# A change to a kernel

A Trainium2 kernel in raw Bass. Each change is traced through the code before it is run; then its result is given, and at the end why.

## The inputs

From the reference program:

~~~python
kernel_name = 'mk_gps_d2_gnn_r16_f355c3'
~~~

The reference program's inputs, by name, type and shape:

~~~text
x: float32 [625, 768]
src: int32 [10000]
dst: int32 [10000]
edge_type_3: int32 [10000]
node_type_3: int32 [625]
L0_gnn_node_emb: float32 [3, 128]
L0_gnn_w_rel1: float32 [3, 896, 896]
L0_gnn_w_root1: float32 [896, 896]
L0_gnn_b1: float32 [896]
L0_gnn_w_rel2: float32 [3, 896, 768]
L0_gnn_w_root2: float32 [896, 768]
L0_gnn_b2: float32 [768]
L0_gnn_w_rel3: float32 [3, 768, 768]
L0_gnn_w_root3: float32 [768, 768]
L0_gnn_b3: float32 [768]
L0_mix_W_qkv: float32 [768, 2304]
L0_mix_b_qkv: float32 [2304]
L0_mix_W_proj: float32 [768, 768]
L0_mix_b_proj: float32 [768]
L0_mix_random_features: float32 [256, 64]
L0_ffn_w_fc: float32 [192, 768]
L0_ffn_b_fc: float32 [192]
L0_ffn_w_proj: float32 [768, 192]
L0_ffn_b_proj: float32 [768]
L0_ffn_alpha_e: float32 [3]
L0_ffn_alpha_r: float32 [3]
L1_gnn_W: float32 [768, 768]
L1_gnn_b: float32 [768]
L1_mix_W_qkv: float32 [768, 2304]
L1_mix_W_proj: float32 [768, 768]
L1_mix_b_proj: float32 [768]
L1_mix_gamma: float32 [768]
L1_mix_beta: float32 [768]
L1_mix_random_features: float32 [256, 64]
L1_ffn_Wg_s: float32 [1, 768, 1536]
L1_ffn_Wu_s: float32 [1, 768, 1536]
L1_ffn_Wd_s: float32 [1, 1536, 768]
L1_ffn_Wg_r: float32 [8, 768, 1536]
L1_ffn_Wu_r: float32 [8, 768, 1536]
L1_ffn_Wd_r: float32 [8, 1536, 768]
L1_ffn_W_router: float32 [768, 8]
L1_ffn_expert_bias: float32 [8]
~~~

## The kernel

This version passes the check below. Parts that the changes do not touch are left out, as marked.

~~~python
from contextlib import ExitStack
import numpy as np
import concourse.bass as bass
from concourse import mybir
F32 = mybir.dt.float32
F32R = mybir.dt.float32r
BF16 = mybir.dt.bfloat16
F16 = mybir.dt.float16
I32 = mybir.dt.int32
U32 = mybir.dt.uint32
ALU = mybir.AluOpType
ACT = mybir.ActivationFunctionType
AX = mybir.AxisListType
P = 128
NODES = 625
TT = (NODES + P - 1) // P
TS = [min(P, NODES - P * t) for t in range(TT)]
ROWS = [(t, 0, P) for t in range(TT - 1)] + [(TT - 1, 0, 112), (TT - 1, 112, TS[TT - 1])]
HN = 314
NT = 2 * HN
D = 768
KD = D // P
# ... lines 23 to 28 left out
RELS = 3
# ... lines 30 to 39 left out
WE_MIX, WE_GNN, WE_MOE = KD * 256, K1 * 256, KD * 384
RING_SLOTS = 2
# ... lines 42 to 46 left out
        self.raw = k.sb("ring_raw", [P, RING_SLOTS, WE_GNN], F32)
        self.hi = k.sb("ring_hi", [P, RING_SLOTS, WE_GNN], F32R)
        self.lo = k.sb("ring_lo", [P, RING_SLOTS, WE_GNN], F32R)
        self.loaded = [k.lasting_sem(f"ring_loaded{i}") for i in range(RING_SLOTS)]
# ... lines 51 to 55 left out
class Stream:
    def __init__(self, ring, chunks):
        self.ring, self.chunks, self.base = ring, chunks, len(ring.parts)
        ring.parts += [len(parts) for _, _, parts in chunks]
        self.freed = {}
        self.next = None
    def split(self, n):
        return self.ring.lo_done, self.base + n + 1
    def views(self, n):
        kt, cols, _ = self.chunks[n]
        slot = (self.base + n) % RING_SLOTS
        return [b[:, slot, 0:kt * cols].rearrange("p (k c) -> p k c", c=cols) for b in (self.ring.hi, self.ring.lo)]
def load_chunk(sp, st, n):
    g, ring = st.base + n, st.ring
    kt, cols, parts = st.chunks[n]
    if g >= RING_SLOTS:
        sp.wait_ge(ring.lo_done, g - RING_SLOTS + 1)
    dst = ring.raw[:, g % RING_SLOTS, 0:kt * cols].rearrange("p (k c) -> p k c", c=cols)
    for c0, c1, src in parts:
        sp.dma_start(dst[:, :, c0:c1], src).then_inc(ring.loaded[g % RING_SLOTS], 16)
def split_chunk(pool, st, n):
    g, ring = st.base + n, st.ring
    size = st.chunks[n][0] * st.chunks[n][1]
    raw, hi, lo = [b[:, g % RING_SLOTS, 0:size] for b in (ring.raw, ring.hi, ring.lo)]
# ... lines 80 to 86 left out
def stream_loads(sp, st):
    for n in range(RING_SLOTS, len(st.chunks)):
        load_chunk(sp, st, n)
    if st.next:
        preload(sp, st.next)
# ... lines 92 to 97 left out
    g, ring = st.base + n, st.ring
# ... lines 99 to 101 left out
def ring_low(dve, st, n):
    if n == len(st.chunks):
        return ring_low(dve, st.next, 0)
    g, ring = st.base + n, st.ring
    size = st.chunks[n][0] * st.chunks[n][1]
    raw, hi, lo = [b[:, g % RING_SLOTS, 0:size] for b in (ring.raw, ring.hi, ring.lo)]
    dve.wait_ge(ring.hi_done, g + 1)
    dve.tensor_tensor(lo, raw, hi.bitcast(F32), ALU.subtract).then_inc(ring.lo_done, 1)
# ... lines 110 to 112 left out
V_CHUNK = (0, 1, 3)
# ... lines 114 to 122 left out
def square_chunks(w):
    return [one_chunk(w, 256, c * 256) for c in range(D // 256)]
# ... lines 125 to 130 left out
def split_product(pe, out, lhs, rhs, first, last):
    for i, (a, b) in enumerate(((0, 0), (0, 1), (1, 0))):
        mm = pe.matmul(out, lhs[a], rhs[b], start=(first and i == 0), stop=(last and i == 2))
    return mm
# ... lines 135 to 142 left out
def feature_major(t):
    return t[:].rearrange("p t d -> p (t d)")[:, 0:KD * NT].rearrange("p (j n) -> p j n", n=NT)
# ... lines 145 to 154 left out
    ts = TS[t]
    for j in range(KD):
        bank = k.banks[2 * (t % 2) + j // 4]
        mm = pe.transpose(bank[:, (j % 4) * P:(j % 4) * P + ts], src[0:ts, j * P:(j + 1) * P], k.ident[0:ts, 0:ts])
# ... lines 159 to 162 left out
        src = k.banks[2 * (t % 2) + b][:, 0:(j1 - j0) * P].rearrange("p (j n) -> p j n", n=P)[:, :, 0:TS[t]]
# ... lines 164 to 167 left out
        src = k.banks[2 * (t % 2) + b][:, 0:(j1 - j0) * P].rearrange("p (j n) -> p j n", n=P)[:, :, 0:TS[t]]
        ins = dve.tensor_tensor(dst[:, j0:j1, 1, t * P:t * P + TS[t]], src,
                                dst[:, j0:j1, 0, t * P:t * P + TS[t]].bitcast(F32), ALU.subtract)
    ins.then_inc(lo_done, 1)
def norm_stats(dve, link, k, src, mean_var):
    for t in range(TT):
        ts = TS[t]
        for h in range(2):
            ins = dve.bn_stats(k.bn[0:ts, t, h, :], src[0:ts, t, h * 384:(h + 1) * 384])
        link(ins)
        dve.bn_aggr(mean_var[0:ts, t, :], k.bn[0:ts, t, :, :].rearrange("p h s -> p (h s)"))
# ... lines 179 to 185 left out
        block = ctx.enter_context(k.nc.Block())
        @block.gpsimd
        def _(pool):
            k.clear_last(pool)
# ... lines 190 to 204 left out
        def _(act):
            act.wait_ge(s["var_ready"], 1)
            act.activation(k.root[:], k.ve[:], ACT.Sqrt).then_inc(s["root_ready"], 1)
            for t in range(TT):
                to_feature_major_act(act, k, k.xt, t, s["turned"], s["hi_done"])
        @block.tensor
        def _(pe):
            for t in range(TT):
                pe.wait_ge(s["xn_ready"], t + 1)
                if t >= 2:
                    pe.wait_ge(s["lo_done"], t - 1)
                turn_tile(pe, k, xn[:, t % slots, :], t).then_inc(s["turned"], 1)
def rsqrt_of_var(dve, link, k, s):
    link(dve.tensor_copy(k.ve[:, 0:1], k.mv[:, 0, 1:2]))
    link(dve.tensor_scalar(k.ve[:], k.mv[:, :, 1], EPS, None, ALU.add))
    rsqrt_of_ve(dve, link, k, s)
def rsqrt_of_ve(dve, link, k, s):
    dve.tensor_copy(k.tmp5[:], k.ve[:]).then_inc(s["var_ready"], 1)
    dve.wait_ge(s["root_ready"], 1)
    link(dve.reciprocal(k.rstd[:], k.root[:]))
    link(dve.tensor_tensor(k.tmp5[:], k.rstd[:], k.rstd[:], ALU.mult))
    link(dve.tensor_tensor(k.tmp5[:], k.tmp5[:], k.ve[:], ALU.mult))
    link(dve.tensor_scalar(k.tmp5[:], k.tmp5[:], -0.5, 1.5, ALU.mult, ALU.add))
    link(dve.tensor_tensor(k.rstd[:], k.rstd[:], k.tmp5[:], ALU.mult))
def phase_attend(k, name, second, b_qkv, rf):
    FUNC = ACT.Exp if second else ACT.Relu
    KV_SCALE = 1.0 / MF if second else 1.0 / (DH * MF)
    with ExitStack() as ctx:
        k.begin(ctx)
        st = k.streams[name]
# ... lines 235 to 242 left out
        at_f = feature_major(k.a)
# ... lines 244 to 255 left out
            k.x_dram = k.nc.dram_tensor("x_dram", (NODES, D), F32).ap()
# ... lines 257 to 266 left out
        block = ctx.enter_context(k.nc.Block())
# ... lines 268 to 284 left out
        def _(sp):
            if second:
                for t, r0, r1 in ROWS:
                    sp.dma_start(k.x_dram[t * P + r0:t * P + r1, :], k.x[r0:r1, t, :]).then_inc(s["saved"], 16)
            stream_loads(sp, st)
# ... lines 290 to 423 left out
        def _(act):
# ... lines 425 to 479 left out
            for p in range(PAIRS):
# ... lines 481 to 519 left out
                if second:
                    if p >= 1:
                        act.wait_ge(s["at_out"], p)
                    for n, hd in enumerate((1, 0)):
                        act.wait_ge(s["at_mm"], 2 * p + n + 1)
                        act.activation(halves(den[own(hd), :]), num_pair(hd)[other(hd), :, 0:HN], ACT.Identity,
                                       bias=tiny[other(hd), 0:1]).then_inc(s["den_f"], 1)
# ... lines 527 to 534 left out
        def _(dve):
# ... lines 536 to 598 left out
            for p in range(PAIRS):
# ... lines 600 to 631 left out
                dve.tensor_tensor(kv[:, 1, :, :], kvf[:], kv[:, 0, :, :].bitcast(F32), ALU.subtract).then_inc(s["kv_lo"], 1)
                if p + 1 < PAIRS:
                    qk_low(p + 1, QUERIES)
                if second:
                    for n, hd in enumerate((1, 0)):
                        dve.wait_ge(s["at_mm"], 2 * p + n + 1)
                        dve.tensor_copy(halves(at_f[own(hd), p, :]), num_pair(hd)[own(hd), :, 0:HN]).then_inc(s["num_f"], 1)
                    dve.wait_ge(s["den_f"], 2 * p + 2)
                    link(dve.reciprocal(den, den))
                    dve.wait_ge(s["num_f"], 2 * p + 2)
                    dve.tensor_tensor(at_f[:, p, :], at_f[:, p, :], den, ALU.mult).then_inc(s["at_out"], 1)
                if p + 6 <= len(st.chunks):
# ... lines 644 to 679 stand in the diff
            k.clear_last(pool)
        @block.tensor
        def _(pe):
            for c in range(3):
                pe.wait_ge(*st.split(c))
                wh = st.views(c)
                for t in range(TT):
                    i = c * TT + t
                    if i >= 2:
                        pe.wait_ge(s["proj_out"], i - 1)
                    for j in range(KD):
                        if i == 0:
                            pe.wait_ge(s["t_lo"], j + 1)
                        mm = split_product(pe, k.banks[4 + i % 2][0:TS[t], 0:256],
# ... lines 694 to 700 stand in the diff
                            for u in range(TT):
                                for h in range(2):
                                    pe.matmul(k.pair[0][:, h, 0:HN], k.ones[:], k.C[:, r, u, h * HN:(h + 1) * HN],
                                              start=(r == 0 and u == 0), stop=(r == RELS - 1 and u == TT - 1))
                        pe.wait_ge(s["over_made"], 1)
                        pe.matmul(k.banks[7][:, 0:2], k.ones[:], over[:], start=True, stop=True).then_inc(s["check_mm"], 1)
# ... lines 707 to 744 stand in the diff
            def upper_digits(t):
                dve.wait_ge(s["quot"], t + 1)
                if t >= 2:
                    dve.wait_ge(s["quot2"], t - 1)
                dve.tensor_scalar(upper[:, t % 2, :], quot[:, t % 2, :], TO_INT, -TO_INT, ALU.add, ALU.add)\
                    .then_inc(s["upper"], 1)
            def digits(t):
                up = upper[:, t % 2, :]
                dve.wait_ge(s["upper"], t + 1)
                dve.scalar_tensor_tensor(k.C[:, 0, t, :], up, -float(BASE), raw[:, t, :], ALU.mult, ALU.add)\
                    .then_inc(s["low"], 1)
                dve.wait_ge(s["quot2"], t + 1)
                dve.tensor_scalar(k.C[:, 2, t, :], quot2[:, t % 2, :], TO_INT, -TO_INT, ALU.add, ALU.add)\
                    .then_inc(s["top_digit"], 1)
                dve.wait_ge(s["top_digit"], t + 1)
# ... lines 760 to 762 left out
            def decode(step):
                if step % 2 == 0:
                    upper_digits(step // 2)
                else:
                    digits(step // 2)
            def largest():
                dve.wait_ge(s["decoded"], TT)
                link(dve.tensor_reduce(checks[:, TT:TT + 1], checks[:, 0:TT], AX.X, ALU.max))
                dve.tensor_scalar(over[:], checks[:, TT:TT + 1].broadcast_to([P, 2]), float(BASE), None, ALU.is_ge)\
                    .then_inc(s["over_made"], 1)
            def steps_to_take():
# ... lines 774 to 778 left out
                link(dve.tensor_tensor(c, a, b, ALU.add))
                link(dve.tensor_scalar(d, c, 0.5, None, ALU.is_gt))
                dve.tensor_scalar(k.steps[:], d, float(STEPS - 1), 1.0, ALU.mult, ALU.add)
                dve.tensor_scalar(k.slots[:, 0:1], d, -float(RELS), float(RELS), ALU.mult, ALU.add)
# ... lines 783 to 836 stand in the diff
TO_INT = 1.5 * 2 ** 23
def count_pieces():
    pieces, seen = [], set()
    for s in range(TT):
# ... lines 841 to 854 left out
def phase_start(k, src, dst, edge_type):
    flat = k.psum[:].rearrange("p b n -> p (b n)")
    with ExitStack() as ctx:
# ... lines 858 to 866 left out
        raw = k.sb("n0_raw", [P, TT * NT], F32)
# ... lines 868 to 870 left out
        block = ctx.enter_context(k.nc.Block())
# ... lines 872 to 895 left out
        def _(dve):
# ... lines 897 to 904 left out
            def low(i):
                t, j0, j1 = X_TURNS[i]
                dve.wait_ge(s["hi_done"], i + 1)
                at = slice(t * P, t * P + TS[t])
# ... lines 909 to 928 left out
            for t in range(TT):
                ts = TS[t]
# ... lines 931 to 993 left out
            "loaded", "iota_made", "chain", "hot", "tile_mm", "added", "recounted",
            "emb_loaded", "own_made", "emb_made", "emb_ready", "emb_hi"))
        block = ctx.enter_context(k.nc.Block())
# ... lines 997 to 1000 left out
        def _(sp):
            for i, e in enumerate((src, dst, edge_type)):
                sp.dma_start(edges_i[:, i, :], e.rearrange("(p j) -> p j", p=EP)).then_inc(s["loaded"], 16)
            sp.dma_start(emb_sb[:], node_emb).then_inc(s["emb_loaded"], 16)
            for r in range(RELS):
                sp.dma_start(type_i[r:r + 1, :], node_type.rearrange("(a n) -> a n", a=1)).then_inc(s["emb_loaded"], 16)
        @block.gpsimd
        def _(pool):
            k.clear_last(pool)
            pool.iota(iota_i[:], [[1, SW]], base=0, channel_multiplier=0).then_inc(s["iota_made"], 1)
            pool.iota(own[:], [[0, 1]], base=0, channel_multiplier=1,
                      allow_small_or_imprecise_dtypes=True).then_inc(s["own_made"], 1)
# ... lines 1013 to 1055 left out
        def _(act):
            act.wait_ge(s["emb_ready"], 1)
            act.activation(halves(k.et[:, 0, 0, :]), k.pair[3][:, :, 0:HN], ACT.Copy).then_inc(s["emb_hi"], 1)
# ... lines 1059 to 1075 left out
def phase_rgcn(k, name, h_in, h_out, d_in, d_out, bias, layer):
    kt, mt = d_in // P, d_out // P
    cuts = column_cuts(d_out)
    with ExitStack() as ctx:
        k.begin(ctx)
        st = k.streams[name]
        y = k.sb(f"{name}_y", [P, 2, TT, 2, 256], F32R)
        room = k.a[:].rearrange("p t d -> p (t d)")
        acc = room[:, RELS * NT:(RELS + 2) * NT].rearrange("p (m n) -> p m n", m=2)
        part = room[:, (RELS + 2) * NT:(RELS + 3) * NT]
# ... lines 1086 to 1104 left out
        block = ctx.enter_context(k.nc.Block())
        @block.sync
        def _(sp):
            sp.dma_start(b[:], bias.rearrange("(m p) -> p m", p=P), allow_slow_non_contiguous=True).then_inc(s["small"], 16)
            stream_loads(sp, st)
# ... lines 1110 to 1124 left out
        def _(pe):
# ... lines 1126 to 1136 left out
            for kind, c, r in jobs:
# ... lines 1138 to 1153 left out
                for m in range(w // P):
# ... lines 1155 to 1169 left out
                    else:
                        pe.wait_ge(*st.split(4 * c + 3))
                        wh = st.views(4 * c + 3)
# ... lines 1173 to 1258 left out
        block = ctx.enter_context(k.nc.Block())
        @block.gpsimd
        def _(pool):
            k.clear_last(pool)
# ... lines 1263 to 1289 left out
def gnn_block(k, I):
    with ExitStack() as ctx:
        k.enter(ctx)
        k.gnn = k.sb("gnn_sb", [P, (RELS * TT + 2 * K1) * NT], F32R)
        k.C_or_spare = k.gnn[:, 0:(RELS + 1) * TT * NT].rearrange("p (r t n) -> p r t n", t=TT, n=NT)
        k.C = k.C_or_spare[:, 0:RELS]
        k.ones = k.sb("ones_r", [P, P], F32R)
        k.steps = k.sb("count_steps", [P, 1], I32)
# ... lines 1298 to 1304 stand in the diff
        hb = k.gnn[:, RELS * TT * NT:].rearrange("p (j a n) -> p j a n", j=K1, a=2)
        first = lambda j: k.xt[:, j, :, :] if j < KD else k.et[:, 0, :, :]
        second = lambda j: hb[:, j, :, :]
        phase_rgcn(k, "g1", first, second, D1, D1, I["L0_gnn_b1"], 0)
        phase_rgcn(k, "g2", second, first, D1, D, I["L0_gnn_b2"], 1)
# ... lines 1310 to 1315 left out
def phase_ffn(k, name, w_fc, b_fc, w_proj, b_proj, alpha_e, alpha_r):
    with ExitStack() as ctx:
# ... lines 1318 to 1328 left out
        bp = k.sb(f"{name}_bp", [P, D], F32)
# ... lines 1330 to 1336 left out
        block = ctx.enter_context(k.nc.Block())
        @block.gpsimd
        def _(pool):
            k.clear_last(pool)
# ... lines 1341 to 1343 left out
        def _(sp):
            sp.dma_start(al[:, 0:3], alpha_e.partition_broadcast(P)).then_inc(s["loaded"], 16)
            sp.dma_start(al[:, 3:6], alpha_r.partition_broadcast(P)).then_inc(s["loaded"], 16)
            sp.dma_start(fc[:], w_fc.rearrange("(g p) d -> p g d", p=HP)).then_inc(s["loaded"], 16)
            sp.dma_start(pr[:], w_proj.rearrange("(k p) h -> p k h", p=P)).then_inc(s["loaded"], 16)
            sp.dma_start(bf[:], b_fc.rearrange("(g p) -> p g", p=HP), allow_slow_non_contiguous=True).then_inc(s["loaded"], 16)
            sp.dma_start(bp[:], b_proj.partition_broadcast(P)).then_inc(s["loaded"], 16)
        @block.vector
        def _(dve):
# ... lines 1353 to 1394 left out
            for i in range(2 * TT):
                t, c = divmod(i, 2)
                x = k.x[0:TS[t], t, c * 384:(c + 1) * 384]
                dve.wait_ge(s["o_mm"], i + 1)
                dve.tensor_tensor(x, k.banks[4 + i % 2][0:TS[t], 0:384], x, ALU.add).then_inc(s["o_read"], 1)
        @block.scalar
        def _(act):
            act.wait_ge(s["w_f"], 1)
            act.activation(w0[:, 0, :, :], w0f[:], ACT.Copy).then_inc(s["w_hi"], 1)
            act.activation(w1[:, 0, :, :], w1f[:], ACT.Copy).then_inc(s["w_hi"], 1)
            for g in range(2):
                act.wait_ge(s["g_in"], g + 1)
                act.activation(g2[:, g, :], g1[:, g, :], ACT.Tanh, scale=GELU_C).then_inc(s["g_tanh"], 1)
            for g in range(2):
                act.wait_ge(s["h_f"], g + 1)
                act.activation(h[:, g, 0, :], hf[:, g, :], ACT.Copy).then_inc(s["h_hi"], 1)
        @block.tensor
        def _(pe):
# ... lines 1413 to 1429 left out
            for i in range(2 * TT):
                t, c = divmod(i, 2)
                if i >= 2:
                    pe.wait_ge(s["o_read"], i - 1)
                for g in range(2):
                    mm = split_product(pe, k.banks[4 + i % 2][0:TS[t], 0:384],
# ... lines 1436 to 1552 stand in the diff
FEWEST_JOBS = (2 * NODES + BLK - 1) // BLK
SPARE = TT * P
TABLES = 4
def phase_router(k, name, w_router, bias, shared_src):
    with ExitStack() as ctx:
# ... lines 1558 to 1564 left out
        at_f = k.sb(f"{name}_at_f", [P, TT, 8], F32)
# ... lines 1566 to 1579 left out
        ones = k.sb(f"{name}_ones", [P, P], BF16)
# ... lines 1581 to 1583 left out
        before = k.sb(f"{name}_before", [P, EXPERTS + 1], F32)
        prod = k.sb(f"{name}_prod", [P, TT, 2, EXPERTS], F32)
        at = k.sb(f"{name}_at", [P, TT, 2], F32)
# ... lines 1587 to 1597 left out
        block = ctx.enter_context(k.nc.Block())
        @block.sync
        def _(sp):
            sp.dma_start(wf[:], weight_view(w_router)).then_inc(s["loaded"], 16)
            sp.dma_start(b[:], bias.partition_broadcast(P)).then_inc(s["loaded"], 16)
            for i in range(RAW):
                load_shared(sp, k, shared_src, i, i)
            for t, r0, r1 in ROWS:
                sp.dma_start(k.xn_dram[t * P + r0:t * P + r1, :], k.a[r0:r1, t, :]).then_inc(s["kept"], 16)
            sp.wait_ge(s["kept"], 16 * len(ROWS))
# ... lines 1608 to 1618 left out
        def _(act):
            act.wait_ge(s["loaded"], 32)
            act.activation(w[:, 0, :, :], wf[:], ACT.Copy).then_inc(s["w_hi"], 1)
            act.wait_ge(s["gap_made"], 1)
            act.activation(ex[:], gap[:], ACT.Exp).then_inc(s["ex_made"], 1)
            act.wait_ge(s["wt_made"], 1)
            act.activation(wt_hl[:, 0, :, :], wt[:], ACT.Copy).then_inc(s["wt_hi"], 1)
        @block.tensor
        def _(pe):
# ... lines 1628 to 1645 left out
            for i in range(2 * TT):
                ts = TS[i // 2]
# ... lines 1648 to 1651 left out
        def _(dve):
# ... lines 1653 to 1664 left out
            for t in range(TT):
                ts = TS[t]
# ... lines 1667 to 1741 left out
RAW = 3
# ... lines 1743 to 1756 left out
        raw = k.moe_raw[:, 0:RAW * WE_MOE].rearrange("p (s n) -> p s n", s=RAW)
# ... lines 1758 to 1765 left out
        loaded = k.moe_loaded
        block = ctx.enter_context(k.nc.Block())
# ... lines 1768 to 1806 left out
            def views(half, i):
                spl = (half * CH + i) % SPL
                return [w[:, spl, :].rearrange("p (k c) -> p k c", c=GC) for w in (whi, wlo)]
# ... lines 1810 to 1905 left out
                    dve.tensor_tensor(x, out_bank(half, i)[0:ts, 0:GC], x, ALU.add).then_inc(s["o_read"], 1)
            run(dve, unit)
CH_COLS = 512
CH_ELEMS = KD // 2 * CH_COLS
HCH = F_MOE // CH_COLS
DC = D // 2
# ... lines 1912 to 1916 left out
RAWS = 9
SHARED_RAWS = 6
HIGH_LEAD = 6
LOW_LEAD = 5
LOADED_BY = (0, 1, 3, 2, 4, 5)
# ... lines 1922 to 1929 left out
        c, part = divmod(i, 4)
# ... lines 1931 to 1933 left out
    src = routed_chunk(weights, i)
    dst = k.moe_raw[:, i * CH_ELEMS:(i + 1) * CH_ELEMS].rearrange("p (k c) -> p k c", k=src.shape[1])
    sp.dma_start(dst, src).then_inc(k.moe_loaded[LOADED_BY[i]], 16)
def phase_routed_experts(k, name, routed, out):
    with ExitStack() as ctx:
        k.begin(ctx)
        more = k.sb(f"{name}_more", [P, (RAWS - SHARED_RAWS) * CH_ELEMS], F32)
        raw = [(k.moe_raw if r < SHARED_RAWS else more)[:, q * CH_ELEMS:(q + 1) * CH_ELEMS]
               for r, q in ((r, r % SHARED_RAWS) for r in range(RAWS))]
# ... lines 1943 to 1960 left out
        loaded = [k.moe_loaded[i] for i in LOADED_BY] + [k.sem(f"{name}_loaded{r}") for r in range(SHARED_RAWS, RAWS)]
        block = ctx.enter_context(k.nc.Block())
# ... lines 1963 to 2132 left out
        def _(pe):
# ... lines 2134 to 2145 left out
            def widen(j, i):
                wait_low(pe, j, i)
                c, part = divmod(i, 4)
# ... lines 2149 to 2158 left out
            def narrow(j, i):
# ... lines 2160 to 2164 left out
                for half in range(2):
                    cols = slice(half * DC, (half + 1) * DC)
# ... lines 2167 to 2224 left out
    def sb(self, name, shape, dt):
        return self.inner.enter_context(self.nc.sbuf_tensor(name, shape, dt))
# ... lines 2227 to 2236 left out
def build(nc, I, out):
    with ExitStack() as ctx:
# ... lines 2239 to 2242 left out
        k.banks = [psum[:, b, :] for b in range(8)]
# ... lines 2244 to 2246 left out
        k.xt = k.sb("xt_sb", [P, KD, 2, NT], F32R)
        k.ident = k.sb("ident", [P, P], F32)
        k.one = k.sb("one", [P, 1], F32)
        k.bn = k.sb("bn", [P, TT, 2, 6], F32)
        k.mv = k.sb("mv", [P, TT, 2], F32)
        k.ve = k.sb("ve", [P, TT], F32)
        k.root = k.sb("root", [P, TT], F32)
        k.rstd = k.sb("rstd", [P, TT], F32)
# ... lines 2255 to 2257 left out
        ring = Ring(k)
        k.streams = {
            "m0": Stream(ring, attend_chunks(I["L0_mix_W_qkv"])),
            "p0": Stream(ring, square_chunks(I["L0_mix_W_proj"])),
            "g1": Stream(ring, rgcn_chunks(I["L0_gnn_w_rel1"], I["L0_gnn_w_root1"])),
# ... lines 2263 to 2270 stand in the diff
            st.next = after
        k.raw_dram = nc.dram_tensor("count_raw_dram", (P, TT * NT), F32).ap()
        k.raw_saved = k.lasting_sem("raw_saved")
        k.summed = k.lasting_sem("counts_summed")
        phase_start(k, I["src"], I["dst"], I["edge_type_3"])
        phase_attend(k, "m0", False, I["L0_mix_b_qkv"], I["L0_mix_random_features"])
        gnn_block(k, I)
        phase_norm(k, "n1")
        phase_ffn(k, "f0", I["L0_ffn_w_fc"], I["L0_ffn_b_fc"], I["L0_ffn_w_proj"], I["L0_ffn_b_proj"],
# ... lines 2280 to 2287 stand in the diff
def kernel(**inputs):
    import numpy as _np
    import concourse.bacc as _bacc
    from concourse import mybir as _mybir
# ... lines 2292 to 2302 left out
~~~

## The check

Each version is built for the chip and then run in the instruction-level simulator with its race detector on. The run must end, and the outputs must be finite and agree with the reference within bounds. A version can fail by a data race, a semaphore race, a deadlock, NaN or inf, wrong values, a read of memory that it has not written, or a refusal by the build. The simulator fills memory that was never written with NaN and refuses most reads of bytes that still belong to an earlier tile.

## Change 1, to the kernel above

~~~diff
--- before.py
+++ after.py
@@ -644,36 +644,29 @@
                     ring_low(dve, st, p + 6)
 CHECK_AT = 12
 INVERSE_AT = (0, 1, 2, 3, 6, 7)
-def phase_project(k, name, second, b_proj, x_src, gamma=None, beta=None):
+def phase_project(k, name, b_proj, x_src):
     with ExitStack() as ctx:
         k.begin(ctx)
         st = k.streams[name]
-        at = k.sb(f"{name}_at", [P, KD, 2, NT], F32R) if second else \
-            k.gnn[:, RELS * TT * NT:(RELS * TT + 2 * KD) * NT].rearrange("p (j a n) -> p j a n", j=KD, a=2)
+        at = k.gnn[:, RELS * TT * NT:(RELS * TT + 2 * KD) * NT].rearrange("p (j a n) -> p j a n", j=KD, a=2)
         bp = k.sb(f"{name}_bp", [P, D], F32)
         at_f = feature_major(k.a)
-        if second:
-            gb = k.sb(f"{name}_gb", [P, 2, D], F32)
-            y_sb = k.sb(f"{name}_y", [P, TT, D], F32)
-        else:
-            raw = k.sb("count_raw", [P, TT, NT], F32)
-            quot = k.sb("digit_quot", [P, 2, NT], F32)
-            upper = k.sb("digit_upper", [P, 2, NT], F32)
-            quot2 = k.sb("digit_quot2", [P, 2, NT], F32)
-            shift = k.sb("digit_shift", [P, 1], F32)
-            over = k.sb("count_over", [P, 2], F32R)
-            checks = k.sb("count_checks", [P, TT + 5], F32)
+        raw = k.sb("count_raw", [P, TT, NT], F32)
+        quot = k.sb("digit_quot", [P, 2, NT], F32)
+        upper = k.sb("digit_upper", [P, 2, NT], F32)
+        quot2 = k.sb("digit_quot2", [P, 2, NT], F32)
+        shift = k.sb("digit_shift", [P, 1], F32)
+        over = k.sb("count_over", [P, 2], F32R)
+        checks = k.sb("count_checks", [P, TT + 5], F32)
         s = signals(k, name, (
-            "small", "x_loaded", "chain", "t_hi", "t_lo", "proj_mm", "proj_out", "var_ready", "root_ready", "raw_loaded", "ones_f", "ones_r",
+            "small", "x_loaded", "chain", "t_hi", "t_lo", "proj_mm", "proj_out", "raw_loaded", "ones_f", "ones_r",
             "shift_made", "quot", "upper", "quot2", "low", "top_digit", "decoded", "over_made", "check_mm"))
         st.freed.update({c: (s["proj_mm"], TT * (c + 1)) for c in range(3)})
-        smalls = 3 if second else 1
         block = ctx.enter_context(k.nc.Block())
         @block.sync
         def _(sp):
-            if not second:
-                sp.wait_ge(k.raw_saved, 16)
-                sp.dma_start(raw[:].rearrange("p t n -> p (t n)"), k.raw_dram).then_inc(s["raw_loaded"], 16)
+            sp.wait_ge(k.raw_saved, 16)
+            sp.dma_start(raw[:].rearrange("p t n -> p (t n)"), k.raw_dram).then_inc(s["raw_loaded"], 16)
             stream_loads(sp, st)
         @block.gpsimd
         def _(pool):
@@ -694,7 +687,7 @@
                                            [at[:, j, a, t * P:t * P + TS[t]] for a in range(2)],
                                            [w[:, j, :] for w in wh], j == 0, j == KD - 1)
                     mm.then_inc(s["proj_mm"], 1)
-                    if not second and i == CHECK_AT:
+                    if i == CHECK_AT:
                         pe.wait_ge(s["ones_r"], 1)
                         pe.wait_ge(s["decoded"], TT)
                         for r in range(RELS):
@@ -707,38 +700,29 @@
         @block.scalar
         def _(act):
             act.dma_start(bp[:], b_proj.partition_broadcast(P)).then_inc(s["small"], 16)
-            if second:
-                act.dma_start(gb[:, 0, :], gamma.partition_broadcast(P)).then_inc(s["small"], 16)
-                act.dma_start(gb[:, 1, :], beta.partition_broadcast(P)).then_inc(s["small"], 16)
             for t, r0, r1 in ROWS:
                 act.dma_start(k.x[r0:r1, t, :], x_src[t * P + r0:t * P + r1, :]).then_inc(s["x_loaded"], 16)
             for t in range(KD):
                 act.activation(at[:, t, 0, :], at_f[:, t, :], ACT.Copy).then_inc(s["t_hi"], 1)
             ring_high(act, st, 1)
-            if not second:
-                act.wait_ge(s["ones_f"], 1)
-                act.activation(k.ones[:], quot[:, 0, 0:P], ACT.Copy).then_inc(s["ones_r"], 1)
-                act.wait_ge(s["shift_made"], 1)
-                act.wait_ge(s["ones_r"], 1)
-                act.wait_ge(s["raw_loaded"], 16)
-                for t in range(TT):
-                    if t >= 2:
-                        act.wait_ge(s["upper"], t - 1)
-                    act.activation(quot[:, t % 2, :], raw[:, t, :], ACT.Identity, bias=shift[:, 0:1],
-                                   scale=1.0 / BASE).then_inc(s["quot"], 1)
-                    act.wait_ge(s["upper"], t + 1)
-                    if t >= 2:
-                        act.wait_ge(s["top_digit"], t - 1)
-                    act.activation(quot2[:, t % 2, :], upper[:, t % 2, :], ACT.Identity, bias=shift[:, 0:1],
-                                   scale=1.0 / BASE).then_inc(s["quot2"], 1)
-                    if t == 2:
-                        ring_high(act, st, 2)
-                ring_high(act, st, 3)
-            if second:
-                ring_high(act, st, 2)
-                ring_high(act, st, 3)
-                act.wait_ge(s["var_ready"], 1)
-                act.activation(k.root[:], k.ve[:], ACT.Sqrt).then_inc(s["root_ready"], 1)
+            act.wait_ge(s["ones_f"], 1)
+            act.activation(k.ones[:], quot[:, 0, 0:P], ACT.Copy).then_inc(s["ones_r"], 1)
+            act.wait_ge(s["shift_made"], 1)
+            act.wait_ge(s["ones_r"], 1)
+            act.wait_ge(s["raw_loaded"], 16)
+            for t in range(TT):
+                if t >= 2:
+                    act.wait_ge(s["upper"], t - 1)
+                act.activation(quot[:, t % 2, :], raw[:, t, :], ACT.Identity, bias=shift[:, 0:1],
+                               scale=1.0 / BASE).then_inc(s["quot"], 1)
+                act.wait_ge(s["upper"], t + 1)
+                if t >= 2:
+                    act.wait_ge(s["top_digit"], t - 1)
+                act.activation(quot2[:, t % 2, :], upper[:, t % 2, :], ACT.Identity, bias=shift[:, 0:1],
+                               scale=1.0 / BASE).then_inc(s["quot2"], 1)
+                if t == 2:
+                    ring_high(act, st, 2)
+            ring_high(act, st, 3)
         @block.vector
         def _(dve):
             link = Link(dve, s["chain"])
@@ -783,54 +767,30 @@
                 dve.memset(k.slots[:, 1:STEPS // RELS], 0)
                 for r in range(1, RELS):
                     dve.memset(k.slots[:, r * (STEPS // RELS):(r + 1) * (STEPS // RELS)], r)
-            if not second:
-                dve.memset(quot[:, 0, 0:P], 1.0).then_inc(s["ones_f"], 1)
-                dve.memset(shift[:], -(BASE / 2 - 1) / BASE).then_inc(s["shift_made"], 1)
+            dve.memset(quot[:, 0, 0:P], 1.0).then_inc(s["ones_f"], 1)
+            dve.memset(shift[:], -(BASE / 2 - 1) / BASE).then_inc(s["shift_made"], 1)
             for j in range(KD):
                 dve.wait_ge(s["t_hi"], j + 1)
                 dve.tensor_tensor(at[:, j, 1, :], at_f[:, j, :], at[:, j, 0, :].bitcast(F32), ALU.subtract)\
                     .then_inc(s["t_lo"], 1)
             ring_low(dve, st, 1)
-            dve.wait_ge(s["small"], 16 * smalls)
+            dve.wait_ge(s["small"], 16)
             dve.wait_ge(s["x_loaded"], 16 * len(ROWS))
-            y_all = y_sb if second else k.x
-            if second:
-                for t in range(TT):
-                    ins = dve.tensor_scalar(y_sb[0:TS[t], t, :], k.x[0:TS[t], t, :], k.mv[0:TS[t], t, 0:1],
-                                            k.rstd[0:TS[t], t:t + 1], ALU.subtract, ALU.mult)
-                link(ins)
             for t in range(TT):
-                ins = dve.tensor_tensor(y_all[0:TS[t], t, :], y_all[0:TS[t], t, :], bp[0:TS[t], :], ALU.add)
+                ins = dve.tensor_tensor(k.x[0:TS[t], t, :], k.x[0:TS[t], t, :], bp[0:TS[t], :], ALU.add)
             link(ins)
             for i in range(3 * TT):
                 c, t = i // TT, i % TT
-                y = y_all[0:TS[t], t, c * 256:(c + 1) * 256]
+                y = k.x[0:TS[t], t, c * 256:(c + 1) * 256]
                 dve.wait_ge(s["proj_mm"], i + 1)
                 dve.tensor_tensor(y, k.banks[4 + i % 2][0:TS[t], 0:256], y, ALU.add).then_inc(s["proj_out"], 1)
-                if not second:
-                    if i < 2 * TT:
-                        decode(i)
-                    if i == 2 * TT - 1:
-                        largest()
+                if i < 2 * TT:
+                    decode(i)
+                if i == 2 * TT - 1:
+                    largest()
                 if i in (TT, 2 * TT):
                     ring_low(dve, st, 1 + i // TT)
-            if not second:
-                steps_to_take()
-            if second:
-                dve.wait_ge(s["proj_out"], 3 * TT)
-                norm_stats(dve, link, k, y_sb, k.mv)
-                rsqrt_of_var(dve, link, k, s)
-                for op in range(4):
-                    for t in range(TT):
-                        ts = TS[t]
-                        y = y_sb[0:ts, t, :]
-                        if op == 0:
-                            ins = dve.tensor_scalar(y, y, k.mv[0:ts, t, 0:1], k.rstd[0:ts, t:t + 1], ALU.subtract, ALU.mult)
-                        elif op == 3:
-                            ins = dve.tensor_tensor(k.x[0:ts, t, :], k.x[0:ts, t, :], y, ALU.add)
-                        else:
-                            ins = dve.tensor_tensor(y, y, gb[0:ts, op - 1, :], ALU.mult if op == 1 else ALU.add)
-                    link(ins)
+            steps_to_take()
 UNROLL = 16
 SW = TT * P
 BASE = 256
@@ -1298,7 +1258,7 @@
         k.slots = k.sb("count_slots", [P, STEPS], I32)
         k.inv = k.a[:].rearrange("p t d -> p (t d)")[:, 0:RELS * NT].rearrange("p (r n) -> p r n", r=RELS)
         k.total_dram = k.nc.dram_tensor("count_total_dram", (P, TT * NT), F32).ap()
-        phase_project(k, "p0", False, I["L0_mix_b_proj"], I["x"])
+        phase_project(k, "p0", I["L0_mix_b_proj"], I["x"])
         k.enter(ctx)
         k.et = k.sb("et_sb", [P, 1, 2, NT], F32R)
         phase_recount(k, I["src"], I["dst"], I["edge_type_3"], I["L0_gnn_node_emb"], I["node_type_3"])
@@ -1436,117 +1396,218 @@
                                        [h[:, g, a, t * P:t * P + TS[t]] for a in range(2)],
                                        [w1[:, a, g, c * 384:(c + 1) * 384] for a in range(2)], g == 0, g == 1)
                 mm.then_inc(s["o_mm"], 1)
-def phase_gcn(k, name, bias):
+DEGREES_AT = 8
+LOOPS_AT = 6
+ROOT_AT = TT + 1
+def phase_mix_out(k, name, b_proj, gamma, beta, x_src, bias):
+    UNITS = 3 * TT
+    BANKS = 6
     with ExitStack() as ctx:
         k.begin(ctx)
         st = k.streams[name]
-        total = k.sb(f"{name}_total", [P, TT, NT], F32)
+        room = k.sb(f"{name}_room", [P, 2 * TT * D], F32R)
+        at = room[:, 0:KD * 2 * NT].rearrange("p (j a n) -> p j a n", j=KD, a=2)
+        y = room[:].rearrange("p (t a d) -> p t a d", t=TT, a=2)
+        at_f = feature_major(k.a)
+        total = k.a[:].rearrange("p t d -> p (t d)")[:, 0:TT * NT].rearrange("p (t n) -> p t n", n=NT)
         adj = k.sb(f"{name}_adj", [P, TT, NT], F32R)
+        y_sb = k.sb(f"{name}_y", [P, TT, D], F32)
+        rows = k.sb(f"{name}_rows", [P, 4, D], F32)
+        bp, gm, bt, bg = [rows[:, i, :] for i in range(4)]
         ones = k.sb(f"{name}_ones", [P, 2], F32)
-        y = k.sb(f"{name}_y", [P, TT, 2, D], F32R)
-        yf = k.sb(f"{name}_yf", [P, 2, 256], F32)
-        bp = k.sb(f"{name}_bp", [P, D], F32)
+        shift = k.sb(f"{name}_shift", [P, TT], F32)
+        deg = k.sb(f"{name}_deg", [P, TT], F32)
+        deg_root = k.sb(f"{name}_deg_root", [P, TT], F32)
+        deg_tmp = k.sb(f"{name}_deg_tmp", [P, TT], F32)
+        dinv = k.sb(f"{name}_dinv", [P, TT], F32)
         s = signals(k, name, (
-            "loaded", "chain", "ones_made", "deg_mm", "var_ready", "root_ready", "looped", "adj_made", "y_mm", "y_f",
+            "rows_loaded", "x_loaded", "total_loaded", "chain", "shift_made", "t_hi", "t_lo", "xn_made", "u_mm", "proj_out",
+            "looped", "adj_made", "deg_mm", "deg_ready", "deg_root", "var_ready", "root_ready", "normed",
             "y_hi", "y_lo", "o_mm", "o_read"))
-        st.freed.update({c: (s["y_mm"], TT * (c + 1)) for c in range(3)})
+        st.freed.update({n: (s["u_mm"], TT * (n + 1)) for n in range(6)})
         block = ctx.enter_context(k.nc.Block())
+        def unit_bank(u):
+            return k.banks[u % BANKS]
         @block.sync
         def _(sp):
-            sp.dma_start(total[:].rearrange("p t n -> p (t n)"), k.total_dram).then_inc(s["loaded"], 16)
-            sp.dma_start(bp[:], bias.partition_broadcast(P)).then_inc(s["loaded"], 16)
-            stream_loads(sp, st)
+            for t, r0, r1 in ROWS:
+                sp.dma_start(k.x[r0:r1, t, :], x_src[t * P + r0:t * P + r1, :]).then_inc(s["x_loaded"], 16)
+            for i, row in enumerate((b_proj, gamma, beta, bias)):
+                sp.dma_start(rows[:, i, :], row.partition_broadcast(P)).then_inc(s["rows_loaded"], 16)
+            load_chunk(sp, st, 2)
+            sp.wait_ge(s["t_lo"], KD)
+            sp.dma_start(total.rearrange("p t n -> p (t n)"), k.total_dram).then_inc(s["total_loaded"], 16)
+            for n in range(3, 6):
+                load_chunk(sp, st, n)
         @block.gpsimd
         def _(pool):
             k.clear_last(pool)
+        @block.tensor
+        def _(pe):
+            def bank_free(u):
+                v = u - BANKS
+                if v >= 2 * UNITS:
+                    pe.wait_ge(s["o_read"], v - 2 * UNITS + 1)
+                elif v >= UNITS:
+                    pe.wait_ge(s["y_lo"], v - UNITS + 1)
+                elif v >= 0:
+                    pe.wait_ge(s["proj_out"], v + 1)
+            for u in range(2 * UNITS):
+                n, t = divmod(u, TT)
+                if t == 0:
+                    pe.wait_ge(*st.split(n))
+                wh = st.views(n)
+                bank_free(u)
+                src = at if u < UNITS else k.xt
+                for j in range(KD):
+                    if u == 0:
+                        pe.wait_ge(s["t_lo"], j + 1)
+                    mm = split_product(pe, unit_bank(u)[0:TS[t], 0:256],
+                                       [src[:, j, a, t * P:t * P + TS[t]] for a in range(2)],
+                                       [w[:, j, :] for w in wh], j == 0, j == KD - 1)
+                mm.then_inc(s["u_mm"], 1)
+                if u == DEGREES_AT:
+                    pe.wait_ge(s["looped"], 1)
+                    for t in range(TT):
+                        for v in range(TT):
+                            mm = pe.matmul(k.banks[7][0:TS[t], 2 * t:2 * t + 2], total[0:TS[v], v, t * P:t * P + TS[t]],
+                                           ones[0:TS[v], :], start=(v == 0), stop=(v == TT - 1))
+                    mm.then_inc(s["deg_mm"], 1)
+            pe.wait_ge(s["adj_made"], 1)
+            pe.wait_ge(s["y_lo"], UNITS)
+            for i in range(2 * TT):
+                t, c = divmod(i, 2)
+                bank_free(2 * UNITS + i)
+                for v in range(TT):
+                    for a in range(2):
+                        mm = pe.matmul(unit_bank(2 * UNITS + i)[0:TS[t], 0:384], adj[0:TS[v], v, t * P:t * P + TS[t]],
+                                       y[0:TS[v], v, a, c * 384:(c + 1) * 384],
+                                       start=(v == 0 and a == 0), stop=(v == TT - 1 and a == 1))
+                mm.then_inc(s["o_mm"], 1)
+        @block.scalar
+        def _(act):
+            for j in range(KD):
+                act.activation(at[:, j, 0, :], at_f[:, j, :], ACT.Copy).then_inc(s["t_hi"], 1)
+            ring_high(act, st, 1)
+            act.wait_ge(s["shift_made"], 1)
+            act.wait_ge(s["x_loaded"], 16 * len(ROWS))
+            for t in range(TT):
+                act.activation(y_sb[0:TS[t], t, :], k.x[0:TS[t], t, :], ACT.Identity, bias=shift[0:TS[t], t:t + 1],
+                               scale=k.rstd[0:TS[t], t:t + 1]).then_inc(s["xn_made"], 1)
+            ring_high(act, st, 2)
+            act.wait_ge(s["looped"], 1)
+            act.activation(adj[:], total, ACT.Copy).then_inc(s["adj_made"], 1)
+            ring_high(act, st, 3)
+            act.wait_ge(s["deg_ready"], 1)
+            act.activation(deg_root[:], deg[:], ACT.Sqrt).then_inc(s["deg_root"], 1)
+            ring_high(act, st, 4)
+            for i in range(UNITS):
+                c, t = divmod(i, TT)
+                act.wait_ge(s["u_mm"], UNITS + i + 1)
+                act.activation(y[0:TS[t], t, 0, c * 256:(c + 1) * 256], unit_bank(UNITS + i)[0:TS[t], 0:256], ACT.Copy,
+                               scale=dinv[0:TS[t], t:t + 1]).then_inc(s["y_hi"], 1)
+                if i == TT - 1:
+                    ring_high(act, st, 5)
+                if i == ROOT_AT:
+                    act.wait_ge(s["var_ready"], 1)
+                    act.activation(k.root[:], k.ve[:], ACT.Sqrt).then_inc(s["root_ready"], 1)
+                if ROOT_AT + 1 <= i < ROOT_AT + 1 + TT:
+                    t = i - ROOT_AT - 1
+                    if t == 0:
+                        act.wait_ge(s["shift_made"], 2)
+                    act.activation(y_sb[0:TS[t], t, :], y_sb[0:TS[t], t, :], ACT.Identity, bias=shift[0:TS[t], t:t + 1],
+                                   scale=k.rstd[0:TS[t], t:t + 1]).then_inc(s["normed"], 1)
         @block.vector
         def _(dve):
             link = Link(dve, s["chain"])
-            link(dve.memset(ones[:], 1.0))
-            ring_low(dve, st, 1)
-            dve.wait_ge(s["loaded"], 32)
-            for t in range(TT):
+            def mean_shift():
+                dve.scalar_tensor_tensor(shift[:], k.mv[:, :, 0], -1.0, k.rstd[:], ALU.mult, ALU.mult)\
+                    .then_inc(s["shift_made"], 1)
+            def inverse_degrees():
+                dve.wait_ge(s["deg_mm"], 1)
+                for t in range(TT):
+                    ins = dve.tensor_copy(deg[0:TS[t], t:t + 1], k.banks[7][0:TS[t], 2 * t:2 * t + 1])
+                link(ins)
+                dve.tensor_copy(deg_tmp[:], deg[:]).then_inc(s["deg_ready"], 1)
+                dve.wait_ge(s["deg_root"], 1)
+                link(dve.reciprocal(dinv[:], deg_root[:]))
+                link(dve.tensor_tensor(deg_tmp[:], dinv[:], dinv[:], ALU.mult))
+                link(dve.tensor_tensor(deg_tmp[:], deg_tmp[:], deg[:], ALU.mult))
+                link(dve.tensor_scalar(deg_tmp[:], deg_tmp[:], -0.5, 1.5, ALU.mult, ALU.add))
+                link(dve.tensor_tensor(dinv[:], dinv[:], deg_tmp[:], ALU.mult))
+            def stats(t):
                 ts = TS[t]
-                ins = dve.tensor_tensor(total[0:ts, t, t * P:t * P + ts], total[0:ts, t, t * P:t * P + ts],
-                                        k.ident[0:ts, 0:ts], ALU.add)
-            ins.then_inc(s["looped"], 1)
-            for t in range(TT):
-                ins = dve.tensor_tensor(k.x[0:TS[t], t, :], k.x[0:TS[t], t, :], bp[0:TS[t], :], ALU.add)
-            link(ins)
-            dve.wait_ge(s["deg_mm"], 1)
-            link(dve.memset(k.ve[:], 1.0))
-            for t in range(TT):
-                ins = dve.tensor_copy(k.ve[0:TS[t], t:t + 1], k.banks[7][0:TS[t], 2 * t:2 * t + 1])
-            link(ins)
-            rsqrt_of_ve(dve, link, k, s)
+                for h in range(2):
+                    ins = dve.bn_stats(k.bn[0:ts, t, h, :], y_sb[0:ts, t, h * 384:(h + 1) * 384])
+                link(ins)
+                dve.bn_aggr(k.mv[0:ts, t, :], k.bn[0:ts, t, :, :].rearrange("p h s -> p (h s)"))
+            def add_rows(t):
+                return dve.tensor_tensor(k.x[0:TS[t], t, :], k.x[0:TS[t], t, :], bt[0:TS[t], :], ALU.add)
             def y_low(i):
                 c, t = divmod(i, TT)
+                cols = slice(c * 256, (c + 1) * 256)
                 dve.wait_ge(s["y_hi"], i + 1)
-                dve.tensor_tensor(y[0:TS[t], t, 1, c * 256:(c + 1) * 256], yf[0:TS[t], i % 2, :],
-                                  y[0:TS[t], t, 0, c * 256:(c + 1) * 256].bitcast(F32), ALU.subtract).then_inc(s["y_lo"], 1)
-            for i in range(3 * TT):
+                dve.scalar_tensor_tensor(y[0:TS[t], t, 1, cols], unit_bank(UNITS + i)[0:TS[t], 0:256], dinv[0:TS[t], t:t + 1],
+                                         y[0:TS[t], t, 0, cols].bitcast(F32), ALU.mult, ALU.subtract).then_inc(s["y_lo"], 1)
+            mean_shift()
+            dve.memset(ones[:], 1.0)
+            link(dve.memset(deg[:], 1.0))
+            for j in range(KD):
+                dve.wait_ge(s["t_hi"], j + 1)
+                dve.tensor_tensor(at[:, j, 1, :], at_f[:, j, :], at[:, j, 0, :].bitcast(F32), ALU.subtract)\
+                    .then_inc(s["t_lo"], 1)
+            ring_low(dve, st, 1)
+            dve.wait_ge(s["rows_loaded"], 64)
+            dve.tensor_tensor(bt, bt, bg, ALU.add)
+            for t in range(TT):
+                dve.wait_ge(s["xn_made"], t + 1)
+                ins = dve.tensor_tensor(y_sb[0:TS[t], t, :], y_sb[0:TS[t], t, :], bp[0:TS[t], :], ALU.add)
+            link(ins)
+            for i in range(UNITS):
                 c, t = divmod(i, TT)
-                dve.wait_ge(s["y_mm"], i + 1)
-                if i >= 2:
-                    dve.wait_ge(s["y_lo"], i - 1)
-                dve.tensor_scalar(yf[0:TS[t], i % 2, :], k.banks[i % 2][0:TS[t], 0:256], k.rstd[0:TS[t], t:t + 1], None,
-                                  ALU.mult).then_inc(s["y_f"], 1)
-                if i >= 1:
-                    y_low(i - 1)
+                part = y_sb[0:TS[t], t, c * 256:(c + 1) * 256]
+                dve.wait_ge(s["u_mm"], i + 1)
+                dve.tensor_tensor(part, unit_bank(i)[0:TS[t], 0:256], part, ALU.add).then_inc(s["proj_out"], 1)
                 if i == TT:
                     ring_low(dve, st, 2)
-            y_low(3 * TT - 1)
+                if i == LOOPS_AT:
+                    dve.wait_ge(s["total_loaded"], 16)
+                    for t in range(TT):
+                        ts = TS[t]
+                        ins = dve.tensor_tensor(total[0:ts, t, t * P:t * P + ts], total[0:ts, t, t * P:t * P + ts],
+                                                k.ident[0:ts, 0:ts], ALU.add)
+                    ins.then_inc(s["looped"], 1)
+                if i == 2 * TT:
+                    ring_low(dve, st, 3)
+                if i == 2 * TT + 2:
+                    inverse_degrees()
+            ring_low(dve, st, 4)
+            dve.wait_ge(s["proj_out"], UNITS)
+            for i in range(UNITS):
+                y_low(i)
+                if i < TT:
+                    stats(i)
+                if i == TT - 1:
+                    ring_low(dve, st, 5)
+                if i == TT:
+                    rsqrt_of_var(dve, link, k, s)
+                    mean_shift()
+                if i in (TT + 1, TT + 2):
+                    add_rows(2 * (i - TT - 1))
+                    link(add_rows(2 * (i - TT - 1) + 1))
+                if i == TT + 3:
+                    link(add_rows(TT - 1))
+                if TT + 4 <= i < 2 * TT + 4:
+                    t = i - TT - 4
+                    dve.wait_ge(s["normed"], t + 1)
+                    link(dve.tensor_tensor(y_sb[0:TS[t], t, :], y_sb[0:TS[t], t, :], gm[0:TS[t], :], ALU.mult))
+                    link(dve.tensor_tensor(k.x[0:TS[t], t, :], k.x[0:TS[t], t, :], y_sb[0:TS[t], t, :], ALU.add))
             for i in range(2 * TT):
                 t, c = divmod(i, 2)
                 x = k.x[0:TS[t], t, c * 384:(c + 1) * 384]
                 dve.wait_ge(s["o_mm"], i + 1)
-                dve.scalar_tensor_tensor(x, k.banks[2 + i % 2][0:TS[t], 0:384], k.rstd[0:TS[t], t:t + 1], x,
+                dve.scalar_tensor_tensor(x, unit_bank(2 * UNITS + i)[0:TS[t], 0:384], dinv[0:TS[t], t:t + 1], x,
                                          ALU.mult, ALU.add).then_inc(s["o_read"], 1)
-        @block.scalar
-        def _(act):
-            ring_high(act, st, 1)
-            act.wait_ge(s["looped"], 1)
-            act.activation(adj[:], total[:], ACT.Copy).then_inc(s["adj_made"], 1)
-            act.wait_ge(s["var_ready"], 1)
-            act.activation(k.root[:], k.ve[:], ACT.Sqrt).then_inc(s["root_ready"], 1)
-            for i in range(3 * TT):
-                c, t = divmod(i, TT)
-                act.wait_ge(s["y_f"], i + 1)
-                act.activation(y[0:TS[t], t, 0, c * 256:(c + 1) * 256], yf[0:TS[t], i % 2, :], ACT.Copy).then_inc(s["y_hi"], 1)
-                if i == TT - 1:
-                    ring_high(act, st, 2)
-        @block.tensor
-        def _(pe):
-            pe.wait_ge(s["looped"], 1)
-            for t in range(TT):
-                for u in range(TT):
-                    mm = pe.matmul(k.banks[7][0:TS[t], 2 * t:2 * t + 2], total[0:TS[u], u, t * P:t * P + TS[t]],
-                                   ones[0:TS[u], :], start=(u == 0), stop=(u == TT - 1))
-            mm.then_inc(s["deg_mm"], 1)
-            for c in range(3):
-                pe.wait_ge(*st.split(c))
-                wh = st.views(c)
-                for t in range(TT):
-                    i = c * TT + t
-                    if i >= 2:
-                        pe.wait_ge(s["y_f"], i - 1)
-                    for j in range(KD):
-                        mm = split_product(pe, k.banks[i % 2][0:TS[t], 0:256],
-                                           [k.xt[:, j, a, t * P:t * P + TS[t]] for a in range(2)],
-                                           [v[:, j, :] for v in wh], j == 0, j == KD - 1)
-                    mm.then_inc(s["y_mm"], 1)
-            pe.wait_ge(s["adj_made"], 1)
-            pe.wait_ge(s["y_lo"], 3 * TT)
-            for i in range(2 * TT):
-                t, c = divmod(i, 2)
-                if i >= 2:
-                    pe.wait_ge(s["o_read"], i - 1)
-                for u in range(TT):
-                    for a in range(2):
-                        mm = pe.matmul(k.banks[2 + i % 2][0:TS[t], 0:384], adj[0:TS[u], u, t * P:t * P + TS[t]],
-                                       y[0:TS[u], u, a, c * 384:(c + 1) * 384],
-                                       start=(u == 0 and a == 0), stop=(u == TT - 1 and a == 1))
-                mm.then_inc(s["o_mm"], 1)
 BLK = P
 JOBS = (2 * NODES + EXPERTS * (BLK - 1)) // BLK
 JC = JOBS + 1
@@ -2263,8 +2324,7 @@
             "g2": Stream(ring, rgcn_chunks(I["L0_gnn_w_rel2"], I["L0_gnn_w_root2"])),
             "g3": Stream(ring, rgcn_chunks(I["L0_gnn_w_rel3"], I["L0_gnn_w_root3"])),
             "m1": Stream(ring, attend_chunks(I["L1_mix_W_qkv"])),
-            "p1": Stream(ring, square_chunks(I["L1_mix_W_proj"])),
-            "gc": Stream(ring, square_chunks(I["L1_gnn_W"])),
+            "p1": Stream(ring, square_chunks(I["L1_mix_W_proj"]) + square_chunks(I["L1_gnn_W"])),
         }
         in_order = list(k.streams.values())
         for st, after in zip(in_order, in_order[1:]):
@@ -2280,8 +2340,7 @@
                   I["L0_ffn_alpha_e"], I["L0_ffn_alpha_r"])
         phase_norm(k, "n2")
         phase_attend(k, "m1", True, None, I["L1_mix_random_features"])
-        phase_project(k, "p1", True, I["L1_mix_b_proj"], k.x_dram, I["L1_mix_gamma"], I["L1_mix_beta"])
-        phase_gcn(k, "gc", I["L1_gnn_b"])
+        phase_mix_out(k, "p1", I["L1_mix_b_proj"], I["L1_mix_gamma"], I["L1_mix_beta"], k.x_dram, I["L1_gnn_b"])
         first_ctx.close()
         k.enter(ctx)
         experts_block(k, I, out)
~~~

### Trace

1. Hunks in order.
- phase_project loses `second`, `gb`, `y_sb`, `var_ready`, `root_ready` and the norm tail; the first-layer branch stays.
- `phase_project(k, "p0", ...)` drops one argument.
- phase_gcn becomes phase_mix_out: buffers `room` (viewed as `at` and `y`), `total` inside `k.a`, `adj`, `y_sb`, `rows`, `ones`, `shift`, `deg`, `deg_root`, `deg_tmp`, `dinv`; banks 0-5 in rotation and bank 7; new semaphores `u_mm`, `proj_out`, `deg_ready`, `deg_root`, `normed` and others.
- Streams "p1" and "gc" merge into "p1" with 6 chunks; the two calls become one.

2. phase_project without `second`. Were removed increments still awaited? `var_ready` and `root_ready` were used only in the removed branch. `smalls` was 1 for p0, and `dve.wait_ge(s["small"], 16)` matches its one DMA. Nothing else changes for p0.

3. Sizes. TT = 5, TS = 128 four times then 113, NT = 628, KD = 6, UNITS = 15. `room` has 2·5·768 = 7680 columns; `at` takes 6·2·628 = 7536, and `y` takes all 7680. `total` takes 3140 columns of `k.a`; `at_f` takes 3768. The new tiles come to about 71 KiB per partition against about 60 KiB before; the full total cannot be formed from the printed lines.

4. Does `total` overwrite `at_f` too soon? The SP queue runs `sp.wait_ge(s["t_lo"], KD)` before that DMA. `t_lo` = 6 means the Vector engine has finished its six subtractions, each after the matching `t_hi`, so both readers of `at_f` are done.

5. Does `y` overwrite `at` too soon? The first write of `y` follows `act.wait_ge(s["u_mm"], UNITS + i + 1)`, 16 at i = 0. Matmuls complete in program order, so units 0-14, the readers of `at`, are finished. That wait holds.

6. PSUM rotation. Unit u uses bank u % 6. u = 6: v = 0, `proj_out` ≥ 1. u = 15: v = 9, `proj_out` ≥ 10. u = 21: v = 15, `y_lo` ≥ 1, and `y_lo` follows `y_hi`, so both readers of bank 3 have left. Output i = 6: v = 30, `o_read` ≥ 1. Bank 7 serves only the degrees. Its five groups are sequential, so a later `start` clears bits of finished columns only. No collision appears.

7. Ring. SP loads chunk 2 after `lo_done` covers chunk 0, chunk 3 after `ring_low(1)`, chunk 4 after `ring_low(2)` at i = 5, chunk 5 after `ring_low(3)` at i = 10. `freed` gives `u_mm` 5, 10, 15, 20 for chunks 0-3. `ring_high`'s body is partly left out; it is taken to wait for its load and for the freed slot.

8. Deadlock? The Tensor engine stops after u = 8 for `looped`, which the Vector engine gives at i = 6, needing `u_mm` 7. `ring_high(3)` needs `u_mm` 10, free once `looped` is given. At i = 12 the Vector engine waits `deg_mm`, given after u = 8, then `deg_root`, which ScalarE gives after `deg_ready`. At i = 5 of the second loop `rsqrt_of_var` waits for `root_ready`; ScalarE reaches that at its i = 6, needing `u_mm` 22. Unit 21 needs `y_lo` 1 and chunk 4, both given. Chunk 5's high half comes at ScalarE's i = 4 and its low half at the Vector engine's i = 4. `normed` 1 comes at ScalarE's i = 7 and is awaited at i = 9. No cycle.

9. `shift`, `k.rstd` and `k.mv`. The second `mean_shift` rewrites `shift` after the Vector engine waited `xn_made` 5, so ScalarE's first reads are past. ScalarE's second reads wait `shift_made` ≥ 2, which follows the linked write of `k.rstd`. `k.mv[:, :, 0]` reads partitions 113-127 of tile 4; whether they are initialized lies in unprinted lines, though `rsqrt_of_var` already reads the neighbouring column over all partitions.

10. `dinv`: who orders its write before each read? The Vector engine writes it in `inverse_degrees()`, called at `if i == 2 * TT + 2:`, i = 12. After `dve.wait_ge(s["deg_root"], 1)` come `link(dve.reciprocal(dinv[:], deg_root[:]))`, three operations on `deg_tmp`, and `link(dve.tensor_tensor(dinv[:], dinv[:], deg_tmp[:], ALU.mult))`. `link` raises only the Vector engine's `chain`; no printed ScalarE wait names that semaphore.

11. The ScalarE reader is `scale=dinv[0:TS[t], t:t + 1]` in the `y_hi` activation. Its preceding waits are `deg_ready` 1, given before `dinv` is computed; the waits of `ring_high(act, st, 4)`; and `u_mm` 16. ScalarE itself gives `deg_root`, so that orders nothing the other way.

12. Could `u_mm` 16 carry the order? Unit 15 waits for `st.split(3)`, that is `ring_low(3)` at i = 10, and for `proj_out` ≥ 10, the increment at i = 9. Both precede `inverse_degrees()` at i = 12. Units 13 and 14 need `proj_out` 8 and 9. The degree matmuls need only `looped`, from i = 6. So the Tensor engine can complete unit 15 while the Vector engine is anywhere in the `dinv` sequence.

13. Could `ring_high(4)` carry it? Freed chunk 2 means `u_mm` 15, with the same ancestry. Chunk 4's load needs `lo_done` of chunk 2, from i = 5. The first Vector increments after `dinv` that could reach ScalarE are `proj_out` 14 and 15 and `ring_low(4)`. Units 19 and 20 need `proj_out` 14 and 15, and unit 20 needs chunk 4. ScalarE's i = 0 read awaits only unit 15, and i = 1, 2, 3 only units 16, 17, 18, with `proj_out` 11, 12, 13. `proj_out` 13 is still incremented before `inverse_degrees()`. At least four reads of `dinv` are therefore unordered against its two writes.

14. Can timing save it? `ring_high(4)` gives ScalarE some work during the five Vector operations, so values may come out right. Elapsed time is not an order: the Trainium skill's architecture page says engines run in parallel and synchronize only through semaphores. `y_low` and the final outputs read `dinv` on the Vector engine itself after the link, so those reads are safe.

15. Remaining places. `ones` is written long before `looped` on the same in-order engine, with a link between. `y_low` has one PSUM input, so its operands are legal. `bt` is summed before later links. `k.xt` is not written here.

16. Weighing: the ring, banks and waits form no cycle, and the reuse of `room` and `k.a` is ordered. The fault is the ScalarE read of `dinv`, which no semaphore orders after the Vector engine's write; it is present on every schedule for a race detector that follows semaphores. Wrong values or a read of unwritten bytes would need an unlucky schedule, and a space refusal cannot be shown. The forecast is a data race on `dinv`.

Verdict before the run: it fails with a data race (chance of passing: 7 in 100).

### Result

The version failed with a data race.

~~~text
RaceCondition: Single-core race (core 0)
READ(p1_dinv) without proper synchronization with prior op WRITE(p1_dinv) which is DVE instruction #1167, but this READ is only synchronized with DVE instructions through #1162.
Prior Instruction I-15018 : DVE TensorTensor wait:S[p1_chain]>=7 out=[dt.float32@p1_dinv_set:[[5, 128], [1, 5]]] in=[dt.float32@p1_dinv_set:[[5, 128], [1, 5]], dt.float32@p1_deg_tmp_set:[[5, 128], [1, 5]]] op=AluOpType.mult  update:S[p1_chain]++1
Current Instruction I-14892 : ACT Activation wait:S[p1_u_mm]>=16 out=[dt.float32r@p1_room_set:[[7680, 128], [1, 256]]] in=[dt.float32@psum_set+1536:[[4096, 128], [1, 256]], 0, dt.float32@p1_dinv_set:[[5, 128], [1, 1]], 0] func=ActivationFunctionType.Copy  update:S[p1_y_hi]++1
~~~

## Trying a fix

Steps 10 to 13 found this fault. WRITE(p1_dinv), DVE #1167, is the closing multiply of `inverse_degrees()`; READ is the `y_hi` activation at `p1_u_mm` >= 16, synchronized only through #1162. ScalarE needs a count incremented after that write: `proj_out` = 15 supplies it, once, before every read.

~~~diff
--- before.py
+++ after.py
@@ -1502,4 +1502,5 @@
             act.activation(deg_root[:], deg[:], ACT.Sqrt).then_inc(s["deg_root"], 1)
             ring_high(act, st, 4)
+            act.wait_ge(s["proj_out"], UNITS)
             for i in range(UNITS):
                 c, t = divmod(i, TT)
~~~

The last two `proj_out` increments follow the linked write of `dinv`, so all fifteen scale reads become ordered. The new wait needs `u_mm` 15 and `deg_root`, which ScalarE has already given; unit 14 needs only `proj_out` 9, so no cycle appears. Count 15 is the total, so no later increment races with it. No space or semaphore is added. What remains is a second fault in the later statistics, normalization or output, which the first stop may have hidden. Chance of passing: 88 in 100.

The patched version passed the check.

The patch cures the race: the check passes with ScalarE held behind the finished `dinv`, though the patched version was not run on a chip. It orders more than needed. `proj_out` 14, from i = 13, already follows the linked write; waiting for `UNITS` also holds ScalarE's first scaled copies behind Vector trip i = 14. That `ring_high` adds no conflicting wait rested on left-out lines.

## Why change 1 failed

A scale operand is a read like any other, and a link orders only its own engine. In the old `phase_gcn` the Vector engine both wrote and applied `k.rstd`, and ScalarE copied `yf` after `y_f`; moving the scale lost that order. A chip could be harmed too: the Trainium skill's architecture page says engines synchronize only through semaphores, so stale `dinv` values could scale the high half of `y`.

The trace in hindsight. The forecast was right, and steps 10 to 13 decided it.

Step 3 is false in "about 71 KiB": 30720 + 12560 + 15360 + 12288 + 108 = 71,036 bytes, or 69.4 KiB.

The count in step 13 holds: units 15 to 18 need `proj_out` 10 to 13, and unit 19 first needs 14.

Steps 7 and 13 rested on `ring_high`'s left-out body; step 9 left open who initialized `k.mv` on partitions 113-127. The patched version, which leaves these lines alone, settles those doubts and the deadlock question for the simulator only.

To carry over. When a per-partition scale moves to another engine, look for a semaphore raised after the last write of the scale tile that the new reader waits on, directly or through other waits; a link on the writer's own engine gives it no order.
